# A change to a kernel

A Trainium2 kernel in Tile. Each change is traced through the code before it is run; then its result is given, and at the end why.

## The inputs

The reference program's inputs, by name, type and shape:

~~~text
L0_attn_x: float32 [8, 1024, 256]
L0_attn_Wg: float32 [384, 256]
L0_attn_Wi: float32 [384, 256]
L0_attn_conv_w: float32 [384, 1, 4]
L0_attn_conv_b: float32 [384]
L0_attn_lru_Wi: float32 [384, 384]
L0_attn_lru_bi: float32 [384]
L0_attn_lru_Wg: float32 [384, 384]
L0_attn_lru_bg: float32 [384]
L0_attn_lam: float32 [384]
L0_attn_Wo: float32 [256, 384]
L0_ffn_W_r: float32 [256, 256]
L0_ffn_W_k: float32 [256, 256]
L0_ffn_W_v: float32 [256, 256]
L0_ffn_mu_r: float32 [256]
L0_ffn_mu_k: float32 [256]
~~~

## The kernel

This version passes the check below. Parts that the changes do not touch are left out, as marked.

~~~python
from contextlib import ExitStack
import concourse.bass as bass
import concourse.tile as tile
from concourse import mybir
from concourse._compat import with_exitstack
from concourse.masks import make_identity
F32 = mybir.dt.float32
AF = mybir.ActivationFunctionType
ALU = mybir.AluOpType
P = 128
NT = 512
BLOCK = 32
X0 = BLOCK
K = 4
LN_EPS = 1e-5
BETA_EPS = 1e-6
HC = 3
DC = 2
COL_CONV_W = 0
COL_CONV_B = COL_CONV_W + K * HC
COL_BI = COL_CONV_B + HC
COL_BG = COL_BI + HC
COL_LAM = COL_BG + HC
COL_MU_R = COL_LAM + HC
COL_MU_K = COL_MU_R + DC
# ... lines 26 to 221 stand in the diff
def kernel_body(
    ctx: ExitStack,
    tc: tile.TileContext,
    x: bass.AP,
    params: bass.AP,
    w_g: bass.AP,
    w_i: bass.AP,
    lru_wi: bass.AP,
    lru_wg: bass.AP,
    w_o: bass.AP,
    w_r: bass.AP,
    w_k: bass.AP,
    w_v: bass.AP,
    out: bass.AP,
):
    nc = tc.nc
    B, S, D = x.shape
    TT = S // P
    HALVES = [slice(h * NT, (h + 1) * NT) for h in range(2)]
    assert S == 2 * NT
    const = ctx.enter_context(tc.tile_pool(name="const", bufs=1))
    psum = ctx.enter_context(tc.tile_pool(name="psum", bufs=1, space=bass.MemoryType.PSUM))
    def fixed(name, shape, dtype=F32):
        return const.tile([P] + shape, dtype, tag=name, name=name)
    par = fixed("par", [COLS])
    half_b = fixed("half_b", [2 * HC])
    mu_rest = fixed("mu_rest", [2 * DC])
    ident = fixed("ident", [P])
    ln_eps = fixed("ln_eps", [1])
    beta_eps = fixed("beta_eps", [1])
    xt = fixed("xt", [TT, D])
    sides = [fixed(f"side{n}", [TT, D]) for n in range(2)]
    mvs = [fixed(f"mv{n}", [TT, nc.vector.BN_AGGR_DIM]) for n in range(3)]
    st = fixed("st", [TT, nc.vector.BN_STATS_DIM])
    stds = [fixed(f"std{n}", [TT]) for n in range(2)]
    xnT = fixed("xnT", [DC, X0 + S])
    mixes = {"k": fixed("xk", [DC, S]), "r": fixed("xr", [DC, S])}
# ... lines 259 to 262 left out
    xsum = fixed("xsum", [4, NT])
    ysum = fixed("ysum", [4, NT])
    r_parts = [fixed(f"rsum{n}", [NT]) for n in range(3)]
    def sums_for(which, s):
        if which == "r":
            own = list(r_parts)
        else:
            home = {"x": xsum, "y": ysum, "v": xsum, "k": sides[s % 2], "o": tr}[which]
            home = home if which in "xyv" else home.rearrange("p a b -> p (a b)")
            own = [home[:, i, :] if which in "xyv" else home[:, i * NT : (i + 1) * NT] for i in range(4)]
        if which in "kr":
            own = [own[0], mixes[which][:, 0, HALVES[1]], own[1], own[2]]
        return own
    def halves_for(which, s):
        if which == "x":
            return lambda c, h: xnT[:, c, X0 + h * NT : X0 + (h + 1) * NT]
# ... lines 279 to 282 left out
    def key_home(s):
        home = ysum.rearrange("p a b -> p (a b)") if s < B - 1 else xt.rearrange("p t d -> p (t d)")
        return home.rearrange("p (c s) -> p c s", s=S)
    fives = [fixed(f"five{n}", [NT]) for n in range(3)]
    banks = [psum.tile([P, NT], F32, tag=f"bank{n}", name=f"bank{n}") for n in range(8)]
    warm = fives[0].bitcast(mybir.dt.bfloat16)[:, 0:NT]
    free = list(range(8))
    five_next = [0]
    def take():
        return free.pop(0)
    def give(b):
        free.append(b)
    def column(c):
        return par[:, c : c + 1]
    def load_weight(engine, name, src):
        family, first = ROWS[name]
        engine.dma_start(families[family][:, :, first * P : first * P + src.shape[2]], src)
# ... lines 300 to 317 left out
    ROWS = {"i": ("u", 0), "g": ("u", HC), "lg": ("l", 0), "li": ("l", HC), **{n: (n, 0) for n in "krvo"}}
    families = {
        "u": fixed("w_u", [DC, 2 * HC * P]),
        "l": fixed("w_l", [HC, 2 * HC * P]),
        **{n: fixed(f"w_{n}", [DC, D]) for n in "krv"},
        "o": fixed("w_o", [HC, D]),
    }
    sums = {n: fixed(f"sum_{n}", [4, HC if n in "ul" else 1, P]) for n in families}
    def block(family, row, c):
        return families[family][:, c, row * P : (row + 1) * P]
    def rows_of(pair, apart):
        return (pair, pair + HC) if apart else (2 * pair, 2 * pair + 1)
    def halve(name):
        nc.gpsimd.tensor_scalar(families[name], families[name], 0.5, None, ALU.mult)
    def weight_sums(family, apart=False):
        order = "p c (r n m) -> p c r n m" if apart else "p c (n r m) -> p c r n m"
        pairs = families[family].rearrange(order, r=2, m=P)
        s = sums[family]
# ... lines 336 to 340 left out
    def product(b, weight, tokens, start=False):
        nc.tensor.matmul(banks[b], weight, tokens, start=start, stop=True, skip_group_check=True)
    def product_by_token(b, weight, tokens, start=False):
        for j in range(4):
            p = slice(j * P, (j + 1) * P)
            nc.tensor.matmul(
                banks[b][:, p],
# ... lines 348 to 351 left out
                skip_group_check=True,
# ... lines 353 to 359 left out
    era = ["early"]
    def at(t, f, *args, of=""):
        shown = args[1:] if f.__code__.co_varnames[:1] == ("s",) else args
        shown = ["LR"[a.start // NT] if isinstance(a, slice) else str(a) for a in shown]
        name = " ".join([of or era[0], f.__name__, *shown]).strip()
        if name in places:
            t = base[0] + places[name]
        steps.append((t, len(steps), f, args, name))
    def pe(f, *args, length=1):
        steps.append((clock[0], len(steps), f, args, ""))
        clock[0] += length
    def now():
        return clock[0]
    class Group:
        def __init__(self, name, family, pair, rows, chunk, tsum, out, third=None, by_token=False, finish=True):
# ... lines 375 to 378 left out
            self.name, self.family, self.pair, self.chunk, self.tsum = name, family, pair, chunk, tsum
            self.out, self.third = out, third
            self.bank = {}
        def at(self, t, f, *args):
            at(t, f, *args, of=self.name)
        def step(self, n):
            T, chunk, third = self.tsum, self.chunk, self.third
            S = [sums[self.family][:, i, self.pair, :] for i in range(4)]
            def A(r, c):
                return block(self.family, self.rows[r], c)
            bank = self.bank
            extra = 1 if third else 0
            def into(key, lhsT, rhs, new=False):
                if new:
                    bank[key] = take()
                self.product(bank[key], lhsT, rhs, start=new)
            def seed():
                bank["B"] = take()
                nc.scalar.copy(banks[bank["B"]], banks[bank["A"]])
            def five():
                self.five = fives[five_next[0] % 3]
                five_next[0] += 1
                nc.scalar.copy(self.five, banks[bank["C"]])
            def fork_c():
                nc.vector.tensor_tensor(banks[bank["C"]], banks[bank["B"]], self.five, ALU.add)
            def fork_d():
                if third:
                    bank["D"] = take()
                    self.d = self.view(banks[bank["D"]])
                else:
                    self.d = self.out(1, 1, None, self.view(self.five))
                nc.vector.tensor_tensor(
                    self.d, self.view(banks[bank["B"]]), self.view(self.five), ALU.add
                )
            def late():
                self.out(1, 1, self.d, self.d)
            def evict(key, r, h):
                self.out(r, h, self.view(banks[bank[key]]))
                give(bank[key])
            t = now()
            if n == 1:
                pe(into, "A", A(0, 0), chunk(0, 0), True)
                pe(into, "C", S[0], T[0], True)
                self.at(t + 1.1, seed)
                self.at(t + 2.1, five)
            elif n == 2:
                pe(into, "A", A(0, 1), chunk(1, 0))
# ... lines 426 to 429 left out
                self.at(now() + 0.1, fork_c)
            elif n == 3:
                pe(into, "B", S[2], T[1])
                pe(into, "C", S[3], chunk(1, 1))
                if third:
                    pe(into, "C", A(0, 2), third(1))
                self.at(t + 1.1, fork_d)
                self.at(now() + 0.1, evict, "C", 0, 1)
                if self.finish:
                    self.at(t + 2.0, late)
            elif n == 4:
                pe(into, "B", A(1, 1), T[3])
                if third:
                    pe(into, "B", A(1, 2), third(0))
                self.at(now() + 0.1, evict, "B", 1, 0)
            else:
                pe(into, "D", A(1, 2), third(1))
                self.at(now() + 0.1, evict, "D", 1, 1)
    def plain(name, family, pair, chunk, chunks, out):
        def one(r, h):
            b = held[r, h] = take()
            for c in range(chunks):
                product(b, block(family, 2 * pair + r, c), chunk(c, h), start=(c == 0))
        def evict(r, h):
            b = held.pop((r, h))
            out(r, h, banks[b])
            give(b)
        held = {}
        for h in range(2):
# ... lines 459 to 464 stand in the diff
            m = (2 * gi + r) % HC
            if 2 * gi + r < HC:
                dst = u[:, m, K - 1 + h * NT : K - 1 + (h + 1) * NT]
                if src is not None and spare is None:
                    nc.scalar.copy(dst, src)
            else:
                dst = g[:, m, HALVES[h]]
                if src is not None:
                    nc.scalar.activation(dst, src, AF.Gelu)
            return dst
        return place
    def l_out(row, h, src):
        m = row % HC
        dst, b = (tr, HC) if row < HC else (ti, 0)
        nc.scalar.activation(
            dst[:, m, HALVES[h]], src, AF.Tanh, bias=half_b[:, b + m : b + m + 1], scale=0.5
        )
# ... lines 482 to 493 left out
    def l_group(s, gi):
        rows = rows_of(gi, s == B - 1)
        return Group(
            f"{'own ' if s == B - 1 else ''}l{gi}",
# ... lines 498 to 505 left out
    def k_group(s):
        ka = key_home(s)
        done = [0, 0]
        def place(r, h, src, spare=None):
            dst = ka[:, r, HALVES[h]]
            if src is not None:
                nc.scalar.activation(dst, src, AF.Relu)
# ... lines 513 to 515 left out
            return dst
        return Group("k", "k", 0, (0, 1), halves_for("k", s), sums_for("k", s), place)
    def quadrant(s, r, h):
        return sides[s % 2][:, 4 * h : 4 * h + 4, r * P : (r + 1) * P]
    def r_group(s):
        def place(r, h, src, spare=None):
            dst = quadrant(s, r, h)
            if src is not None:
                nc.scalar.activation(dst, src, AF.Tanh, scale=0.5)
            return dst
# ... lines 526 to 545 left out
    def load(s, t, n):
        nc.sync.dma_start(
            xt[:, t : t + n, :],
            x[s, t * P : (t + n) * P, :].rearrange("(t p) d -> p t d", p=P),
        )
    def load_for_squares(s):
        n = P // BLOCK
        for i in range(n):
            rows = x[s, i * S // n : (i + 1) * S // n, :].rearrange("(t c) d -> c t d", c=BLOCK)
            nc.sync.dma_start(xt[i * BLOCK : (i + 1) * BLOCK], rows)
    def stats(s, t, n):
        for a in range(t, t + n):
            nc.vector.bn_stats(st[:, a, :], xt[:, a, :])
        for a in range(t, t + n):
            nc.vector.bn_aggr(mvs[s % 3][:, a, :], st[:, a, :])
    def deviation(s, t=0, n=TT):
        nc.scalar.activation(
            stds[s % 2][:, t : t + n], mvs[s % 3][:, t : t + n, 1], AF.Sqrt, bias=ln_eps
        )
    def inverse(s, t, n):
        r, m = stds[s % 2][:, t : t + n], mvs[s % 3][:, t : t + n, 0]
        nc.vector.reciprocal(r, r)
        nc.vector.scalar_tensor_tensor(m, m, -1.0, r, ALU.mult, ALU.mult)
    def normalize(s, t, n, engine=None):
        for a in range(t, t + n):
            xa = xt[:, a, :]
            r, m = stds[s % 2][:, a : a + 1], mvs[s % 3][:, a, 0:1]
            if engine is nc.vector:
                nc.vector.tensor_scalar(xa, xa, r, m, ALU.mult, ALU.add)
            else:
                nc.scalar.activation(xa, xa, AF.Identity, bias=m, scale=r)
    def transposes(s, c, h):
        b = take()
        for t in range(4):
            nc.tensor.matmul(
                banks[b][:, t * P : (t + 1) * P],
                xt[:, 4 * h + t, c * P : (c + 1) * P],
                ident,
                is_transpose=True,
                start=(t == 0),
                stop=True,
                skip_group_check=True,
            )
        tbank[s, c, h] = b
    tbank = {}
    def put_transposed(s, c, h, engine=None):
        b = tbank.pop((s, c, h))
        dst = xnT[:, c, X0 + h * NT : X0 + (h + 1) * NT]
        if engine is nc.vector:
            nc.vector.tensor_copy(dst, banks[b])
        else:
            nc.scalar.copy(dst, banks[b])
        give(b)
    def squares(s, t):
        src = xt[:, t : t + 4, :].rearrange("p t (k e) -> p t k e", e=BLOCK)
        dst = turned_home()[:, :, t : t + 4, :].rearrange("p k t e -> p t k e")
# ... lines 602 to 605 left out
    def spread(s, i, j):
        n = P // BLOCK
        src = turned_home()[i * BLOCK : (i + 1) * BLOCK].rearrange("c (k j) t e -> c k j (t e)", k=DC)[:, :, j]
        dst = xnT[j * BLOCK : (j + 1) * BLOCK, :, X0 + i * S // n : X0 + (i + 1) * S // n]
        nc.sync.dma_start(dst, src)
    def token_sum(s, which, i):
        dst, half = sums_for(which, s), halves_for(which, s)
# ... lines 613 to 619 left out
    def token_sums(t, s, which):
        for i in range(4):
            at(t + i / 10, token_sum, s, which, i)
    MU = {"k": COL_MU_K, "r": COL_MU_R}
    def mix_before(which, c):
# ... lines 625 to 628 left out
    def mix(which, c):
        dst = mixes[which][:, c, :]
# ... lines 631 to 633 left out
    def by_token(w, lhs, t, chunks, b=None):
        if b is None:
            b = take()
        for j in range(2):
            for c in chunks:
                nc.tensor.matmul(
# ... lines 640 to 644 left out
                    skip_group_check=True,
# ... lines 646 to 652 left out
    def value(s, t):
        b = token_bank.pop(("v", t))
        o = sides[s % 2][:, t : t + 2, :]
        nc.vector.scalar_tensor_tensor(o, o, 1.0, two_tiles(b), ALU.add, ALU.mult)
        give(b)
    def add_x(s):
        rows = x[s].rearrange("(t p) d -> p t d", p=P)
# ... lines 660 to 662 left out
    def add_hawk(s, t, pieces=1):
        b = token_bank.pop(("o", s, t))
# ... lines 665 to 670 left out
        give(b)
    def out_rows(s, t, n):
        return out[s, t * P : (t + n) * P, :].rearrange("(t p) d -> p t d", p=P)
    def conv_first(m):
# ... lines 675 to 681 left out
    def conv_rest(m, k):
# ... lines 683 to 690 left out
    def decay(m):
        r = rate[:, m : m + 1]
        nc.scalar.activation(tr[:, m, :], tr[:, m, :], AF.Exp, bias=r, scale=r)
    def decay_square(m):
        nc.scalar.activation(q[:, m, :], tr[:, m, :], AF.Square)
    def decay_rest(m):
        nc.vector.tensor_scalar(q[:, m, :], q[:, m, :], -1.0, 1.0, ALU.mult, ALU.add)
    def beta(m):
        nc.scalar.activation(q[:, m, :], q[:, m, :], AF.Sqrt, bias=beta_eps)
    def gated_input(m, p=slice(0, S)):
        nc.vector.scalar_tensor_tensor(ti[:, m, p], ti[:, m, p], 1.0, y[:, m, p], ALU.add, ALU.mult)
    def scaled_input(m, p=slice(0, S)):
        nc.vector.scalar_tensor_tensor(ti[:, m, p], ti[:, m, p], 0.5, q[:, m, p], ALU.mult, ALU.mult)
    def recur(m, p=slice(0, S)):
        before = 0.0 if p.start == 0 else q[:, m, p.start - 1 : p.start]
        nc.vector.tensor_tensor_scan(q[:, m, p], tr[:, m, p], ti[:, m, p], before, ALU.mult, ALU.add)
    def gated_state(s, m, p=slice(0, S)):
        g = gs[s % 2]
        nc.vector.tensor_tensor(g[:, m, p], g[:, m, p], q[:, m, p], ALU.mult)
    def tp(s):
        for h in range(2):
            for c in range(DC):
                pe(transposes, s, c, h, length=0.5)
                at(now() + 0.1, put_transposed, s, c, h)
    def turned(t, s):
        for n in range(2):
            at(t + 2 * n, squares, s, 4 * n)
        for i in range(P // BLOCK):
            for j in range(P // BLOCK):
                at(t + 4 + i / 10 + j / 100, spread, s, i, j)
        if s + 1 < B:
            load_next(t + 5, s + 1)
    def load_next(t, s):
        at(t, load_for_squares, s)
        for a in range(TT):
            at(t + 12 + a, stats, s, a, 1)
    def values(s, t):
        pe(v_product, s, t, length=2)
        at(now() + 0.1, value, s, t)
        if t == TT - 2:
            at(now() + 1, add_x, s)
    def outs(s, t, pieces=1, add=0):
        if (s, t) == (B - 1, 0):
            pe(o_product, s, t, range(2), length=2)
            pe(o_product, s, t, range(2, HC))
        else:
            pe(o_product, s, t, length=3)
        at(max(add, now() + 0.1), add_hawk, s, t, pieces)
    def mixing(act, dve, which):
        for c in range(DC):
            at(act + 1.3 * c, mix_before, which, c)
            at(dve + 1.6 * c, mix, which, c)
    def chain(s, b, last):
        if s + 2 < B:
            at(b + 7.2, deviation, s + 2)
            at(b + 10, inverse, s + 2, 0, TT)
        for m in range(HC):
            at(b + [7.3, 8.5, 10.5][m], beta, m)
            at(b + [0.5, 1.7, 7.5][m], gated_input, m)
            at(b + [9, 13.2, 19][m], scaled_input, m)
            for h in range(2):
                at(b + [10.3, 15.2, 20.5][m] + 1.5 * h, recur, m, HALVES[h])
            at(b + (43 + m / 2 if last else 32.6 + m / 2), gated_state, s, m)
    def convolution(act, dve):
        for m in range(HC):
            at(act[m], conv_first, m)
            for k in range(1, K):
                at(dve[m] + 1.5 * (k - 1), conv_rest, m, k)
    def decays(b):
        for m in range(HC):
            at(b + [2.2, 2.3, 5.3][m], decay, m)
            at(b + [4, 6, 7][m], decay_square, m)
            at(b + [9.5, 10.5, 11.5][m], decay_rest, m)
    with tc.manual_schedule():
# ... lines 765 to 767 left out
        make_identity(nc, ident)
        for t in range(0, TT, 2):
            load(0, t, 2)
            if t == 2:
                load_weight(nc.scalar, "i", w_i)
                nc.scalar.dma_start(par, params)
                nc.scalar.preload_act_table(AF.Sqrt)
        load_weight(nc.sync, "g", w_g)
        load_weight(nc.sync, "k", w_k)
        load_weight(nc.sync, "r", w_r)
        load_weight(nc.sync, "lg", lru_wg)
        load_weight(nc.sync, "li", lru_wi)
        load_weight(nc.sync, "v", w_v)
        load_weight(nc.sync, "o", w_o)
        nc.gpsimd.memset(xnT[:, :, X0 - 1 : X0], 0.0)
        nc.gpsimd.memset(u[:, :, 0 : K - 1], 0.0)
        def busy(n):
            for _ in range(n):
# ... lines 786 to 817 stand in the diff
        token_sums(9, 0, "k")
        mixing(10, 12, "r")
        token_sums(16, 0, "r")
        at(8, halve, "v")
        at(1.5, weight_sums, "k")
        at(13, weight_sums, "r")
        at(30.0, weight_sums, "l")
        at(40, weight_sums, "v")
        at(41, weight_sums, "o")
        for n, f in enumerate(decay_rate()):
            def constant(n, f=f):
                f()
            at(45.7 + n / 100, constant, n)
        clock[0] = 0.0
        lgs = {}
        era[0] = ""
        for s in range(B):
            b = base[0] = now()
            first, last = s == 0, s == B - 1
            places.clear()
            places.update(PLACES["last" if last else ["first", "second", "middle"][min(s, 2)]])
            us = [u_group(s, n) for n in range(3)]
# ... lines 840 to 846 stand in the diff
                us[2].step(2)
                ks.step(1)
                us[1].step(3)
                us[2].step(3)
                ks.step(2)
                rs.step(1)
                us[1].step(4)
                us[2].step(4)
                ks.step(3)
                rs.step(2)
                ks.step(4)
                rs.step(3)
                rs.step(4)
            else:
                before = lgs[s - 1]
                os = o_group(s - 1)
                us[0].step(1)
                before.step(4)
                us[0].step(2)
                before.step(5)
                chain(s - 1, b, last)
                token_sums(b + 12, s, "r")
                us[1].step(1)
                ks.step(1)
                us[0].step(3)
                us[1].step(2)
                ks.step(2)
                us[0].step(4)
                us[2].step(1)
                us[1].step(3)
                ks.step(3)
                us[2].step(2)
                us[1].step(4)
                ks.step(4)
                rs.step(1)
                us[2].step(3)
                rs.step(2)
                us[2].step(4)
                rs.step(3)
            if first:
                convolution((8.2, 9.5, 20.3), (14.2, 20.2, 25.2))
                for t in range(TT):
                    at(b + 31 + t / 100, stats, 1, t, 1, of="second")
                at(b + 33, deviation, 1)
                at(b + 34, inverse, 1, 0, TT)
            else:
                start = b + 28
                convolution((b + 22, b + 25, b + 28), (start, start + 4.5, start + 9))
            if not last:
                for t in range(TT):
                    at(b + (36 if first else 20) + t, normalize, s + 1, t, 1)
                if not first:
                    turned(b + 28, s + 1)
            if first:
                for t in range(0, TT, 2):
                    values(s, t)
                token_sums(now() - 0.1, s, "y")
                ls[0].step(1)
                ls[0].step(2)
                ls[1].step(1)
            elif not last:
                token_sums(b + 36.5, s, "v")
                vs.step(1)
                rs.step(4)
                vs.step(2)
                token_sums(b + 41.5, s - 1, "o")
                os.step(1)
                vs.step(3)
                os.step(2)
                vs.step(4)
                at(now() + 1, add_x, s)
                token_sums(now() + 1.1, s, "y")
# ... lines 919 to 924 left out
            if not last:
                if first:
                    ls[0].step(3)
                    tp(1)
                    load_next(now() + 1, 2)
                late = 1.5
                token_sums(now() + late, s + 1, "x")
                mixing(now() + late + 0.5, now() + late + 3.5, "k")
                token_sums(now() + late + 6.7, s + 1, "k")
                mixing(now() + late + 3.1, now() + late + 6.7, "r")
                if not first:
# ... lines 936 to 939 left out
                decays(now())
# ... lines 941 to 947 left out
            else:
                token_sums(b + 36.5, s, "v")
# ... lines 950 to 952 left out
                at(b + 8, weight_sums, "l", True)
                token_sums(now(), s, "y")
# ... lines 955 to 958 left out
                at(now() + 1, add_x, s)
# ... lines 960 to 964 left out
                d = now()
# ... lines 966 to 974 left out
                e = now()
# ... lines 976 to 978 left out
                era[0] = "own"
                for t in range(0, TT, 2):
                    outs(s, t, 2)
                L, R = HALVES
                at(d - 4, decay, 0)
                at(d - 3, decay_square, 0)
                at(d - 2, decay_rest, 0)
                at(d + 8, decay, 1)
                at(d + 8.1, decay_square, 1)
                at(d + 8.5, decay_rest, 1)
                at(d + 10.2, beta, 0)
                at(d + 10.3, beta, 1)
                at(d + 17.2, decay, 2)
                at(d + 17.3, decay_square, 2)
                at(e - 1.5, decay_rest, 2)
                at(e + 0.2, beta, 2)
                at(d + 1.2, gated_input, 0)
                at(d + 11.3, scaled_input, 0)
                at(d + 15.16, recur, 0, L)
                at(d + 15.17, recur, 0, R)
                at(e + 0.4, gated_state, s, 0, L)
                at(e + 0.5, gated_state, s, 1, L)
                at(e + 2.0, gated_state, s, 0, R)
                at(e + 2.1, gated_state, s, 1, R)
                at(d + 9, gated_input, 1)
                at(d + 15.4, scaled_input, 1)
                at(d + 15.5, recur, 1)
                at(e - 0.5, gated_input, 2, L)
                at(e + 1.7, gated_input, 2, R)
                for p, t in ((L, 1.4), (R, 4.4)):
                    at(e + t, scaled_input, 2, p)
                    at(e + t + 0.1, recur, 2, p)
                    at(e + t + 0.2, gated_state, s, 2, p)
# ... lines 1012 to 1014 left out
def kernel(**inputs):
# ... lines 1016 to 1021 left out
    def transposed(w):
        w = w.T
        return _np.ascontiguousarray(w.reshape(-1, P, w.shape[1]).transpose(1, 0, 2))
    def columns(v):
        return v.reshape(-1, P).T
# ... lines 1027 to 1060 left out
~~~

## The check

Each version is built for the chip and then run in the instruction-level simulator with its race detector on. The run must end, and the outputs must be finite and agree with the reference within bounds. A version can fail by a data race, a semaphore race, a deadlock, NaN or inf, wrong values, a read of memory that it has not written, or a refusal by the build. The simulator fills memory that was never written with NaN and refuses most reads of bytes that still belong to an earlier tile. Tile gives a tile its slot at its first write; tiles of one tag take their slots in the order in which the code first writes them, while other ready work may be reordered; a deadlock over slots is found when the kernel is built.

## Change 1, to the kernel above

~~~diff
--- before.py
+++ after.py
@@ -26,196 +26,12 @@
 COLS = COL_MU_K + DC
 PLACES = {
     "first": {
-        "early weight_sums u": 0.0, "u0_0 evict 0 0": 2.36, "u0_0 evict 1 0": 3.49,
-        "early weight_sums k": 3.93, "early parameters": 3.98, "early weight_sums r": 3.99,
-        "early load 0 8": 4.0, "early mix_before k 0": 4.0, "early token_sum x 0": 4.88,
-        "early token_sum x 2": 5.16, "early mix_before k 1": 5.2, "early mix k 0": 6.32,
-        "u0_0 evict 0 1": 6.43, "early mix_before r 0": 7.11, "early token_sum x 1": 7.82,
-        "u0_0 evict 1 1": 8.36, "early mix k 1": 8.98, "u1 seed": 9.36, "conv_first 1": 10.05,
-        "early token_sum k 0": 10.48, "second stats 0 1": 10.52, "u2 seed": 11.39,
-        "second stats 1 1": 11.39, "early token_sum x 3": 11.65, "u1 five": 12.07,
-        "second stats 2 1": 12.26, "u2 five": 12.75, "early token_sum k 1": 12.81,
-        "second stats 3 1": 13.13, "u1 evict A 0 0": 13.44, "early token_sum k 2": 13.97,
-        "early mix_before r 1": 14.12, "u1 fork_c": 14.36, "early token_sum k 3": 15.13,
-        "second stats 4 1": 15.17, "conv_first 0": 15.35, "early halve v": 16.29, "u2 fork_c": 16.36,
-        "k seed": 17.36, "early mix r 0": 18.02, "u1 fork_d": 19.52, "u2 evict A 0 0": 19.54,
-        "early token_sum r 0": 19.68, "second stats 5 1": 20.32, "u1 evict C 0 1": 20.36,
-        "early weight_sums l": 20.85, "k five": 21.05, "u2 fork_d": 21.36, "conv_first 2": 21.73,
-        "second stats 6 1": 22.17, "u2 evict C 0 1": 23.07, "k evict A 0 0": 23.75,
-        "early constant 0": 24.44, "early mix r 1": 24.45, "u1 late": 24.7, "r seed": 25.37,
-        "k fork_c": 25.93, "early constant 1": 26.05, "early token_sum r 1": 26.09, "r five": 26.36,
-        "second stats 7 1": 26.73, "u2 late": 27.05, "early token_sum r 2": 27.26,
-        "u1 evict B 1 0": 27.73, "u2 evict B 1 0": 28.41, "early constant 2": 28.42,
-        "early token_sum r 3": 28.61, "early constant 3": 28.75, "k fork_d": 29.36,
-        "early weight_sums v": 29.77, "deviation": 30.59, "k late": 30.96, "inverse 0 8": 31.27,
-        "early weight_sums o": 31.64, "r fork_c": 32.27, "conv_rest 0 1": 32.88, "k evict B 1 0": 33.03,
-        "r fork_d": 34.36, "k evict C 0 1": 34.78, "conv_rest 0 2": 34.93, "conv_rest 1 1": 36.33,
-        "r evict A 0 0": 37.77, "conv_rest 0 3": 37.82, "r evict C 0 1": 38.44, "r evict B 1 0": 39.13,
-        "conv_rest 2 1": 39.31, "r late": 39.8, "normalize 0 1": 40.48, "token_sum y 0": 40.8,
-        "normalize 1 1": 41.18, "normalize 2 1": 41.88, "conv_rest 1 2": 41.95, "normalize 3 1": 42.58,
-        "normalize 4 1": 43.28, "conv_rest 2 2": 43.45, "normalize 5 1": 43.98, "normalize 6 1": 44.68,
-        "conv_rest 1 3": 44.93, "l0 seed": 45.24, "l0 five": 45.85, "conv_rest 2 3": 45.9,
-        "normalize 7 1": 46.3, "value 0": 46.89, "token_sum y 1": 46.89, "value 6": 47.56,
-        "token_sum y 2": 47.88, "l0 evict A 0 0": 48.22, "value 4": 48.3, "token_sum y 3": 49.02,
-        "l0 fork_c": 49.36, "value 2": 50.17, "early constant 4": 50.97, "add_x": 51.13,
-        "l1 seed": 51.13, "early constant 16": 51.15, "early constant 5": 51.34,
-        "early constant 6": 51.66, "l1 five": 51.82, "early constant 7": 51.99, "l0 fork_d": 52.36,
-        "early constant 8": 53.17, "early constant 9": 53.49, "early constant 10": 53.81,
-        "early constant 11": 54.14, "l0 evict C 0 1": 54.36, "early constant 12": 54.46,
-        "early constant 13": 54.78, "early constant 14": 54.94, "put_transposed 0 0": 54.96,
-        "early constant 15": 55.11, "early constant 17": 55.4, "put_transposed 1 0": 55.44,
-        "early constant 18": 55.58, "put_transposed 0 1": 56.01, "load_for_squares": 56.36,
-        "put_transposed 1 1": 56.69, "token_sum x 0": 56.86, "mix_before k 0": 57.38,
-        "token_sum x 2": 58.02, "l0 evict B 1 0": 58.6, "mix k 0": 59.18, "mix_before k 1": 59.4,
-        "l1 evict A 0 0": 60.63, "token_sum x 1": 60.68, "l1 fork_c": 61.36, "mix_before r 0": 61.43,
-        "token_sum k 0": 61.84, "mix k 1": 63.0, "l2 seed": 63.36, "l2 five": 64.36,
-        "token_sum x 3": 64.5, "l0 evict D 1 1": 65.05, "l1 fork_d": 65.36, "token_sum k 1": 65.67,
-        "mix_before r 1": 65.84, "stats 0 1": 66.17, "token_sum k 2": 66.83, "stats 1 1": 67.03,
-        "decay 0": 67.07, "stats 2 1": 67.9, "token_sum k 3": 67.99, "l1 evict C 0 1": 68.41,
-        "stats 3 1": 68.77, "decay_square 0": 69.21, "l2 evict A 0 0": 70.32, "l2 fork_c": 70.36,
-        "decay 1": 71.12, "mix r 0": 71.17, "l1 evict B 1 0": 72.47, "mix r 1": 72.66, "decay 2": 73.27,
-        "decay_rest 0": 74.16, "l1 evict D 1 1": 74.61, "l2 fork_d": 74.97, "decay_square 1": 75.41,
-        "stats 4 1": 75.77, "l2 evict C 0 1": 76.52, "stats 5 1": 76.64, "decay_square 2": 77.32,
-        "stats 6 1": 78.86, "stats 7 1": 79.73, "decay_rest 1": 81.18, "decay_rest 2": 85.65
     },
     "second": {
-        "token_sum r 0": -1.03, "token_sum r 1": 0.27, "gated_input 0": 1.43, "u0 seed": 2.43,
-        "token_sum r 2": 2.86, "u0 five": 3.11, "token_sum r 3": 4.02, "beta 0": 5.29,
-        "gated_input 1": 5.99, "u0 fork_c": 7.42, "l2 evict B 1 0": 8.02, "scaled_input 0": 8.22,
-        "u0 evict A 0 0": 8.82, "u1 seed": 9.5, "l2 evict D 1 1": 10.18, "recur 0 L": 10.45,
-        "u1 five": 10.98, "k seed": 11.67, "gated_input 2": 11.91, "k five": 12.35, "u0 fork_d": 13.33,
-        "recur 0 R": 14.14, "beta 1": 14.53, "u1 fork_c": 15.59, "u0 evict C 0 1": 15.76,
-        "scaled_input 1": 16.4, "u1 evict A 0 0": 16.44, "k evict A 0 0": 17.12, "beta 2": 17.81,
-        "k fork_c": 17.82, "gated_state 0": 18.62, "u0 evict B 1 0": 19.03, "u2 seed": 19.72,
-        "scaled_input 2": 20.05, "u2 five": 20.4, "deviation": 21.08, "conv_first 0": 21.46,
-        "u1 fork_d": 21.48, "token_sum o 0": 21.48, "recur 1 L": 22.64, "u1 evict C 0 1": 22.81,
-        "conv_first 1": 23.49, "k fork_d": 24.09, "conv_first 2": 24.83, "recur 2 L": 24.9,
-        "k late": 26.18, "u2 fork_c": 26.36, "k evict C 0 1": 27.0, "inverse 0 8": 27.17,
-        "recur 1 R": 27.54, "normalize 0 1": 28.79, "recur 2 R": 28.98, "r seed": 29.49,
-        "k evict B 1 0": 30.16, "gated_state 1": 30.43, "u2 fork_d": 31.86, "token_sum v 2": 31.86,
-        "r five": 31.96, "normalize 1 1": 32.64, "gated_state 2": 33.01, "normalize 2 1": 33.34,
-        "r fork_c": 34.31, "token_sum v 0": 34.31, "u2 evict A 0 0": 35.13, "conv_rest 0 1": 35.2,
-        "u1 evict B 1 0": 35.81, "u2 evict C 0 1": 36.49, "r fork_d": 36.69, "token_sum v 1": 36.69,
-        "r evict A 0 0": 37.17, "conv_rest 0 2": 37.84, "v seed": 38.36, "normalize 3 1": 39.04,
-        "token_sum o 1": 39.32, "v five": 39.74, "squares 0": 39.9, "normalize 4 1": 40.42,
-        "token_sum v 3": 40.48, "normalize 5 1": 41.11, "v evict A 0 0": 41.36, "token_sum o 2": 41.63,
-        "normalize 6 1": 41.81, "v fork_c": 42.36, "normalize 7 1": 42.51, "token_sum o 3": 42.78,
-        "u2 evict B 1 0": 43.2, "squares 4": 43.37, "o seed": 44.02, "o five": 44.7,
-        "conv_rest 0 3": 44.78, "spread 0 0": 44.94, "spread 0 1": 45.01, "spread 0 2": 45.08,
-        "spread 0 3": 45.15, "spread 1 0": 45.22, "spread 1 1": 45.29, "spread 1 2": 45.36,
-        "r evict B 1 0": 45.38, "spread 1 3": 45.43, "spread 2 0": 45.5, "r evict C 0 1": 46.05,
-        "v fork_d": 46.27, "token_sum y 0": 46.43, "r late": 46.74, "v evict C 0 1": 47.06,
-        "u1 late": 47.41, "conv_rest 1 1": 47.86, "u2 late": 48.09, "o fork_c": 49.36,
-        "conv_rest 2 1": 49.93, "spread 2 1": 49.94, "spread 2 2": 50.08, "spread 2 3": 50.32,
-        "spread 3 0": 50.55, "spread 3 1": 50.78, "spread 3 2": 51.0, "spread 3 3": 51.23,
-        "conv_rest 1 2": 51.33, "load_for_squares": 51.47, "o fork_d": 52.81, "conv_rest 2 2": 53.61,
-        "l0 seed": 54.36, "conv_rest 1 3": 55.11, "l0 five": 55.36, "mix_before k 0": 56.5,
-        "conv_rest 2 3": 56.6, "mix_before k 1": 57.58, "o evict A 0 0": 57.87, "token_sum y 1": 57.87,
-        "v evict B 1 0": 58.56, "mix_before r 0": 58.61, "token_sum y 2": 58.88,
-        "l0 evict A 0 0": 59.78, "token_sum y 3": 60.02, "l0 fork_c": 60.36, "mix_before r 1": 60.58,
-        "o evict C 0 1": 61.16, "token_sum x 0": 61.18, "token_sum x 2": 62.34, "l1 seed": 62.36,
-        "v late": 63.5, "token_sum x 1": 64.3, "l0 fork_d": 64.36, "l1 five": 64.47, "stats 0 1": 65.17,
-        "add_x": 65.47, "mix k 0": 65.89, "l0 evict C 0 1": 66.36, "decay 0": 67.3, "stats 1 1": 67.39,
-        "token_sum x 3": 67.39, "stats 2 1": 68.26, "token_sum k 0": 68.55, "l0 evict B 1 0": 68.64,
-        "stats 3 1": 69.13, "decay_square 0": 69.44, "mix k 1": 69.86, "l1 evict A 0 0": 70.55,
-        "l1 fork_c": 71.36, "token_sum k 1": 71.52, "stats 4 1": 72.17, "l0 evict D 1 1": 72.36,
-        "token_sum k 2": 72.68, "stats 5 1": 73.03, "l2 seed": 73.36, "mix r 0": 73.85,
-        "decay 1": 74.05, "token_sum k 3": 75.34, "l1 fork_d": 75.36, "l2 five": 75.39,
-        "decay_square 1": 76.07, "stats 6 1": 76.17, "mix r 1": 76.89, "l1 evict C 0 1": 77.36,
-        "decay 2": 78.3, "decay_rest 0": 78.39, "decay_rest 1": 79.2, "l2 evict A 0 0": 79.64,
-        "l2 fork_c": 80.36, "decay_square 2": 80.44, "stats 7 1": 81.17, "decay_rest 2": 81.89,
-        "l1 evict B 1 0": 82.36, "l1 evict D 1 1": 83.36, "l2 fork_d": 84.36, "l2 evict C 0 1": 94.36
     },
     "middle": {
-        "token_sum r 0": -1.17, "gated_input 0": -0.0, "beta 0": 0.33, "token_sum r 1": 1.42,
-        "u0 seed": 1.56, "beta 1": 2.24, "scaled_input 0": 2.58, "u0 five": 3.47, "token_sum r 2": 4.01,
-        "beta 2": 4.15, "recur 0 L": 5.17, "u0 evict A 0 0": 5.38, "u0 fork_c": 6.63,
-        "token_sum r 3": 6.63, "l2 evict B 1 0": 7.56, "recur 0 R": 7.79, "l2 evict D 1 1": 9.16,
-        "gated_input 1": 9.32, "u1 seed": 9.96, "k seed": 10.64, "gated_input 2": 10.75,
-        "u1 five": 11.32, "k five": 12.01, "scaled_input 1": 12.17, "u0 fork_d": 13.6,
-        "deviation": 14.19, "gated_state 0": 14.4, "u0 evict C 0 1": 14.57, "u1 evict A 0 0": 15.25,
-        "u1 fork_c": 15.83, "conv_first 0": 15.93, "token_sum o 0": 15.99, "scaled_input 2": 17.15,
-        "k evict A 0 0": 17.28, "u0 evict B 1 0": 18.36, "k fork_c": 18.58, "conv_first 1": 19.19,
-        "recur 1 L": 19.38, "u2 seed": 20.53, "recur 2 L": 20.84, "u2 five": 21.21, "u1 fork_d": 22.29,
-        "u1 evict C 0 1": 22.36, "inverse 0 8": 23.1, "conv_first 2": 23.19, "k fork_d": 23.47,
-        "recur 1 R": 24.27, "k late": 24.53, "normalize 0 1": 25.21, "recur 2 R": 25.73,
-        "k evict C 0 1": 25.91, "u2 fork_c": 27.18, "normalize 1 1": 27.71, "gated_state 1": 27.98,
-        "k evict B 1 0": 28.41, "gated_state 2": 29.4, "r seed": 30.19, "token_sum v 0": 30.82,
-        "r five": 30.87, "u2 fork_d": 31.36, "normalize 2 1": 31.55, "token_sum v 2": 31.98,
-        "normalize 3 1": 32.26, "normalize 4 1": 32.95, "squares 0": 33.12, "token_sum v 1": 33.14,
-        "token_sum o 1": 34.19, "r fork_c": 34.36, "u2 evict A 0 0": 34.76, "conv_rest 0 1": 34.97,
-        "u1 evict B 1 0": 35.33, "u2 evict C 0 1": 36.0, "r fork_d": 36.44, "token_sum v 3": 36.44,
-        "r evict A 0 0": 36.69, "normalize 5 1": 37.36, "conv_rest 0 2": 37.59, "v seed": 38.36,
-        "normalize 6 1": 39.04, "token_sum o 2": 39.08, "v five": 39.74, "conv_rest 0 3": 40.23,
-        "normalize 7 1": 40.42, "u2 evict B 1 0": 41.11, "token_sum o 3": 41.72, "r evict B 1 0": 41.79,
-        "v fork_c": 42.36, "r evict C 0 1": 42.47, "token_sum y 0": 42.87, "r late": 43.14,
-        "squares 4": 43.16, "o seed": 43.82, "o five": 44.5, "conv_rest 1 1": 44.57,
-        "spread 0 0": 44.74, "spread 0 1": 44.81, "spread 0 2": 44.87, "spread 0 3": 44.94,
-        "spread 1 0": 45.01, "spread 1 1": 45.08, "spread 1 2": 45.15, "u1 late": 45.18,
-        "spread 1 3": 45.22, "spread 2 0": 45.29, "u2 late": 45.86, "v fork_d": 46.06,
-        "conv_rest 2 1": 46.86, "v evict A 0 0": 48.34, "o fork_c": 49.36, "spread 2 1": 49.85,
-        "conv_rest 1 2": 49.93, "spread 2 2": 49.95, "spread 2 3": 50.1, "spread 3 0": 50.34,
-        "spread 3 1": 50.57, "spread 3 2": 50.8, "spread 3 3": 51.02, "load_for_squares": 51.26,
-        "v evict C 0 1": 51.33, "o fork_d": 52.12, "conv_rest 2 2": 52.92, "l0 seed": 54.36,
-        "conv_rest 1 3": 54.42, "l0 five": 55.36, "conv_rest 2 3": 55.91, "mix_before k 0": 56.29,
-        "o evict A 0 0": 57.4, "token_sum y 1": 57.4, "mix_before k 1": 57.51, "v evict B 1 0": 58.2,
-        "token_sum y 2": 58.56, "mix_before r 0": 58.74, "token_sum y 3": 59.72,
-        "l0 evict A 0 0": 59.96, "l0 fork_c": 60.36, "mix_before r 1": 60.76, "token_sum x 0": 60.88,
-        "o evict C 0 1": 61.16, "token_sum x 2": 62.04, "l1 seed": 62.36, "v late": 63.2,
-        "token_sum x 1": 64.0, "l1 five": 64.17, "l0 fork_d": 64.36, "add_x": 65.16, "mix k 0": 65.17,
-        "l0 evict C 0 1": 66.36, "mix k 1": 66.66, "decay 0": 67.3, "stats 0 1": 68.16,
-        "token_sum k 0": 68.16, "l0 evict B 1 0": 68.64, "stats 1 1": 69.03, "token_sum x 3": 69.32,
-        "decay_square 0": 69.44, "stats 2 1": 69.9, "token_sum k 1": 70.49, "l1 evict A 0 0": 70.55,
-        "stats 3 1": 70.77, "l1 fork_c": 71.5, "token_sum k 2": 71.65, "stats 4 1": 72.3,
-        "l0 evict D 1 1": 72.36, "token_sum k 3": 72.81, "stats 5 1": 73.17, "l2 seed": 73.36,
-        "mix r 0": 73.97, "decay 1": 74.05, "l2 five": 75.39, "l1 fork_d": 75.47,
-        "decay_square 1": 76.07, "mix r 1": 76.27, "l1 evict C 0 1": 77.36, "decay_rest 0": 77.77,
-        "decay 2": 78.3, "decay_rest 1": 78.58, "stats 6 1": 79.39, "l2 evict A 0 0": 79.64,
-        "l2 fork_c": 80.36, "decay_square 2": 80.44, "stats 7 1": 81.17, "decay_rest 2": 81.89,
-        "l1 evict B 1 0": 82.36, "l1 evict D 1 1": 83.36, "l2 fork_d": 84.36, "l2 evict C 0 1": 94.36
     },
     "last": {
-        "token_sum r 0": -1.17, "gated_input 0": -0.0, "beta 0": 0.33, "token_sum r 1": 1.42,
-        "u0 seed": 1.56, "beta 1": 2.24, "scaled_input 0": 2.58, "u0 five": 3.47, "token_sum r 2": 4.01,
-        "beta 2": 4.15, "recur 0 L": 5.17, "u0 evict A 0 0": 5.38, "u0 fork_c": 6.63,
-        "token_sum r 3": 6.63, "l2 evict B 1 0": 7.56, "recur 0 R": 7.79, "l2 evict D 1 1": 9.16,
-        "weight_sums l True": 9.24, "u1 seed": 9.96, "k seed": 10.64, "u1 five": 11.32, "k five": 12.01,
-        "u0 fork_d": 12.36, "gated_input 1": 13.17, "u0 evict C 0 1": 13.36, "conv_first 0": 14.19,
-        "gated_input 2": 14.59, "u1 evict A 0 0": 15.53, "u1 fork_c": 16.02, "k evict A 0 0": 16.36,
-        "scaled_input 1": 16.82, "k fork_c": 18.25, "u0 evict B 1 0": 18.36, "scaled_input 2": 19.05,
-        "conv_first 1": 19.19, "conv_rest 0 1": 20.48, "u2 seed": 20.53, "u2 five": 21.21,
-        "u1 fork_d": 21.97, "u1 evict C 0 1": 22.36, "conv_rest 0 2": 22.78, "u1 late": 23.05,
-        "conv_first 2": 23.73, "k fork_d": 24.28, "conv_rest 0 3": 25.08, "k late": 25.24,
-        "u2 evict A 0 0": 25.93, "u2 fork_c": 26.58, "k evict C 0 1": 26.61, "token_sum y 0": 26.74,
-        "conv_rest 1 1": 27.9, "k evict B 1 0": 28.4, "conv_rest 2 1": 29.39, "r seed": 30.18,
-        "r five": 30.86, "token_sum v 0": 30.88, "u2 fork_d": 31.36, "u1 evict B 1 0": 31.55,
-        "token_sum v 2": 32.05, "u2 late": 32.33, "u2 evict C 0 1": 33.0, "conv_rest 1 2": 33.2,
-        "r evict A 0 0": 33.69, "r fork_c": 34.42, "token_sum v 1": 34.42, "u2 evict B 1 0": 34.82,
-        "conv_rest 2 2": 35.2, "r fork_d": 36.69, "token_sum v 3": 36.69, "r evict C 0 1": 37.36,
-        "conv_rest 1 3": 37.84, "v seed": 38.36, "r late": 39.04, "conv_rest 2 3": 39.32,
-        "v five": 39.72, "r evict B 1 0": 40.4, "token_sum y 1": 40.81, "v evict A 0 0": 41.36,
-        "token_sum y 2": 41.96, "v fork_c": 42.36, "token_sum y 3": 43.12, "own l0 seed": 43.36,
-        "recur 1 L": 44.28, "own l0 five": 44.36, "v fork_d": 45.73, "v evict C 0 1": 46.52,
-        "recur 2 L": 47.33, "own l0 evict A 0 0": 48.36, "v late": 48.78, "own l0 fork_c": 49.59,
-        "v evict B 1 0": 50.38, "recur 1 R": 51.18, "add_x": 51.35, "own l1 seed": 51.36,
-        "own l1 five": 52.36, "own l0 fork_d": 53.36, "gated_state 0": 54.17,
-        "own l0 evict C 0 1": 55.36, "recur 2 R": 55.59, "own decay 0": 56.3, "gated_state 1": 57.05,
-        "own l0 evict B 1 0": 57.64, "own decay_square 0": 58.44, "gated_state 2": 58.47,
-        "own l1 evict A 0 0": 59.55, "own decay_rest 0": 59.9, "own l1 fork_c": 60.7,
-        "own beta 0": 62.37, "own l2 seed": 63.59, "own l2 five": 64.28, "own l1 fork_d": 64.36,
-        "own l0 evict D 1 1": 66.46, "own l1 evict C 0 1": 67.26, "own gated_input 0": 67.42,
-        "own decay 1": 68.2, "own scaled_input 0": 68.98, "own l1 evict B 1 0": 69.54,
-        "own decay_square 1": 70.34, "own recur 0 L": 70.55, "own l2 evict A 0 0": 71.45,
-        "own l1 evict D 1 1": 72.25, "own l2 fork_c": 72.36, "own decay_rest 1": 73.17,
-        "own gated_input 1": 73.97, "own gated_state 0 L": 75.38, "own beta 1": 75.61,
-        "own l2 fork_d": 76.36, "own scaled_input 1": 77.17, "own recur 1": 79.39,
-        "own l2 evict C 0 1": 79.86, "own l2 evict B 1 0": 80.66, "own decay 2": 81.46,
-        "own gated_input 2 L": 82.09, "own gated_state 1 L": 82.9, "own decay_square 2": 82.94,
-        "own gated_state 1 R": 83.69, "own l2 evict D 1 1": 84.03, "own decay_rest 2": 84.49,
-        "own gated_input 2 R": 85.29, "own recur 0 R": 86.1, "own beta 2": 86.94,
-        "own scaled_input 2 L": 88.34, "own recur 2 L": 89.28, "own gated_state 2 L": 90.86,
-        "own scaled_input 2 R": 91.66, "own gated_state 0 R": 92.45, "own recur 2 R": 93.25,
-        "own gated_state 2 R": 94.85
     },
 }
 @with_exitstack
@@ -459,6 +275,31 @@
             for r in range(2):
                 pe(one, r, h, length=chunks)
                 at(now() + 0.1, evict, r, h, of=name)
+    def plain_quarters(name, family, pair, out):
+        def quarter(r, f):
+            h, n = divmod(f, 2)
+            if n == 0:
+                held[r, h] = take()
+            p = slice(n * NT // 2, (n + 1) * NT // 2)
+            for c in range(DC):
+                nc.tensor.matmul(
+                    banks[held[r, h]][:, p],
+                    block(family, 2 * pair + r, c),
+                    xnT[:, c, X0 + f * NT // 2 : X0 + (f + 1) * NT // 2],
+                    start=(n == 0 and c == 0),
+                    stop=True,
+                    skip_group_check=True,
+                )
+        def evict(r, h):
+            b = held.pop((r, h))
+            out(r, h, banks[b])
+            give(b)
+        def step(f, r):
+            pe(quarter, r, f)
+            if f % 2:
+                at(now() + 0.1, evict, r, f // 2, of=name)
+        held = {}
+        return step
     def u_out(s):
         g = gs[s % 2]
         def place(gi, r, h, src, spare=None):
@@ -786,32 +627,62 @@
                 b = take()
                 nc.tensor.matmul(banks[b], warm[:, 0:P], warm, start=True, stop=True)
                 give(b)
-        def prepare(h):
-            stats(0, 4 * h, 2)
-            stats(0, 4 * h + 2, 2)
-            deviation(0, 4 * h, 4)
-            inverse(0, 4 * h, 4)
-            for t in range(4):
-                normalize(0, 4 * h + t, 1, nc.vector if t % 2 == 0 else None)
-        def turn(h):
-            for c in range(DC):
-                transposes(0, c, h)
-            for c in range(DC):
-                put_transposed(0, c, h, nc.vector if c else None)
+        def early_stats(f):
+            stats(0, 2 * f, 2)
+        def early_deviation(f):
+            deviation(0, 2 * f, 2)
+        def early_inverse(f):
+            inverse(0, 2 * f, 2)
+        def early_normalize(f, t):
+            normalize(0, 2 * f + t, 1, nc.vector if t else None)
+        def early_transposes(f):
+            b = tbank["early", f] = take()
+            for n in range(4):
+                c, t = divmod(n, 2)
+                nc.tensor.matmul(
+                    banks[b][:, n * P : (n + 1) * P],
+                    xt[:, 2 * f + t, c * P : (c + 1) * P],
+                    ident,
+                    is_transpose=True,
+                    start=(n == 0),
+                    stop=True,
+                    skip_group_check=True,
+                )
+        def early_put(f):
+            b = tbank.pop(("early", f))
+            dst = xnT[:, :, X0 + 2 * f * P : X0 + 2 * (f + 1) * P]
+            nc.scalar.copy(dst, banks[b].rearrange("p (c s) -> p c s", c=DC))
+            give(b)
+        def early_ready(t, f):
+            at(t, early_stats, f)
+            at(t + 0.1, early_deviation, f)
+            at(t + 0.2, early_inverse, f)
+            for n in range(2):
+                at(t + 0.3 + n / 10, early_normalize, f, n)
+        def early_turn(f):
+            pe(early_transposes, f, length=0.5)
+            at(now() + 0.1, early_put, f)
         def parameters():
             nc.vector.tensor_scalar(half_b, par[:, COL_BI : COL_BG + HC], 0.5, None, ALU.mult)
             nc.vector.tensor_scalar(
                 mu_rest, par[:, COL_MU_R : COL_MU_K + DC], -1.0, 1.0, ALU.mult, ALU.add
             )
-        busy(26)
-        prepare(0)
-        turn(0)
-        busy(4)
+        busy(15)
+        for f in range(2):
+            early_stats(f)
+            early_deviation(f)
+            early_inverse(f)
+            for n in range(2):
+                early_normalize(f, n)
+            if f == 0:
+                early_transposes(0)
+                early_put(0)
+                busy(2)
         places.update(PLACES["first"])
         at(0.02, parameters)
         at(1.0, weight_sums, "u")
-        at(0.05, prepare, 1)
-        at(3.99, turn, 1)
+        early_ready(0.1, 2)
+        early_ready(1.8, 3)
         at(4.5, load, 1, 0, TT)
         token_sums(4.05, 0, "x")
         mixing(4.2, 5.5, "k")
@@ -840,7 +711,12 @@
             ls = [l_group(s, n) for n in range(3)]
             ks, rs, vs = k_group(s), r_group(s), v_group(s)
             if first:
-                plain("u0_0", "u", 0, us[0].chunk, DC, us[0].out)
+                quarters = plain_quarters("u0_0", "u", 0, us[0].out)
+                for f in range(4):
+                    quarters(f, 0)
+                    if f < 3:
+                        early_turn(f + 1)
+                    quarters(f, 1)
                 us[1].step(1)
                 us[2].step(1)
                 us[1].step(2)
~~~

### Trace

1. The diff in order.
 - `PLACES`: all four dictionaries become empty, so `at` never replaces its `t`. This touches the emission time of every step named in them.
 - `plain_quarters` is added: matmuls into banks `held[r, h]`, 256 columns at a time, reading `xnT` and weights `u`.
 - `prepare` and `turn` go. `early_stats`, `early_deviation`, `early_inverse`, `early_normalize`, `early_transposes` and `early_put` come in, on two token tiles (256 tokens) for each f; `early_normalize` takes one tile per call. They touch `xt`, `st`, `mvs[0]`, `stds[0]`, one PSUM bank and `xnT`.
 - The prologue: `busy(15)`, f = 0 prepared and put, f = 1 only prepared, then `early_ready(0.1, 2)` and `early_ready(1.8, 3)`.
 - The main loop: `plain(...)` becomes four quarter rounds with `early_turn(f + 1)` in between.
 No new pool tag or fixed tile appears.

2. Shapes of the new transposes. `c, t = divmod(n, 2)` gives (0,0), (0,1), (1,0), (1,1). Each fp32 transpose writes 128 columns, so the four fill 512 fp32 columns, one 2 KiB bank. `banks[b].rearrange("p (c s) -> p c s", c=DC)` is [128, 2, 256]. The destination `xnT[:, :, X0 + 256f : X0 + 256(f+1)]` is also [128, 2, 256]. For f = 3 it ends at X0 + 1024, the tile's end. Shapes and order agree, and ScalarE may read PSUM.

3. Does `start=(n == 0 and c == 0)` lose a sum in `quarter`? For f = 0, r = 0: the c = 0 matmul starts the bank, clears its written bits, and writes columns 0..255. The c = 1 matmul adds there. For f = 1, columns 256..511 have clear bits, so c = 0 overwrites them and c = 1 adds. The Trainium skill's PSUM page gives this rule: `first_mm` clears bits over the bank, and a later matmul overwrites where a bit is clear. Row r = 1 takes another bank, and the transposes between the quarters take a third. f = 2 takes fresh banks with h = 1. The sums hold.

4. Bank ownership. Row 0 and row 1 each hold a bank for two quarters; `early_transposes` takes one more and `early_put` gives it. `evict` at h = 0 gives both back after their second quarter. Around the second pair at most a few of eight banks are held, before the groups for `us[1]` and `us[2]` start. `free.pop(0)` is not exhausted by the new steps.

5. Emission times. `pe` appends `(clock[0], len(steps), f, args, "")`; `at` appends `(t, len(steps), ...)`. The sorting lines (1012 to 1014) are left out. The tuple layout, and the old table's numbers alongside PE positions, show time as the key.
 With `clock[0] = 0.0`:
 - `quarters(0,0)` 0.0; transposes f = 1 at 1.0, `early_put` 1 at 1.6; `quarters(0,1)` 1.5, clock 2.5.
 - `quarters(1,0)` 2.5, evict 3.6; transposes f = 2 at 3.5, `early_put` 2 at 4.1; `quarters(1,1)` 4.0, evict 5.1, clock 5.0.
 - `quarters(2,0)` 5.0; transposes f = 3 at 6.0, `early_put` 3 at 6.6; `quarters(2,1)` 6.5.
 - `quarters(3,0)` 7.5, evict 8.6; `quarters(3,1)` 8.5, evict 9.6.
 Each quarter comes after its own put: f = 1 at 2.5 after 1.6, f = 2 at 5.0 after 4.1, f = 3 at 7.5 after 6.6. PE consumers of the u0_0 rows are satisfied.

6. Is each prepare emitted before its transpose? `early_ready(0.1, 2)` puts steps at 0.1 to 0.4, transposes at 3.5. `early_ready(1.8, 3)` puts steps at 1.8 to 2.2, transposes at 6.0. Both fine as such. Each `stds` and `mvs` slice covers tiles 2f and 2f+1, the ones normalized.

7. Who else touches `xt` between 2.2 and 6.0? The unchanged line `at(4.5, load, 1, 0, TT)` writes all eight tiles `xt[:, 0:8, :]` with sequence 1. Its name "early load 0 8" is no longer in `places`, so it stays at 4.5. The removed code had `at(3.99, turn, 1)` ahead of it. Now `early_transposes(3)` at 6.0 reads `xt[:, 6]` and `xt[:, 7]` after that load. Dependency tracking follows emission order, so the transpose waits for the load and reads raw tokens 768..1023 of sequence 1. That is a properly ordered read of the wrong data: finite, but wrong values in `xnT`, and no race.

8. Who else reads `xnT` early? `token_sums(4.05, 0, "x")` gives 4.05, 4.15, 4.25 and 4.35. `mixing(4.2, 5.5, "k")` gives `mix_before` at 4.2 and 5.5, `mix` at 5.5 and 7.1. Writers of `xnT` by 4.05: the `memset` of column X0 - 1, put 0 (tokens 0..255) and put 1 (tokens 256..511). Put 2 comes at 4.1 and put 3 at 6.6.
 Do the sums need the second half? `halves_for("x")` returns `xnT[:, c, X0 + h * NT : X0 + (h + 1) * NT]`. The bodies of `token_sum` and `mix_before` are left out. The sums are the two-by-two combinations of chunk and half used as T[0] to T[3], so they cannot all be made from h = 0. `mix` fills `mixes[which][:, c, :]`, all 1024 tokens, through `mix` at 5.5 for c = 0, also ahead of put 3.

9. Could anything else have filled tokens 768..1023 of `xnT` by then? `put_transposed` for sequence 0 is no longer called; `tp(1)` and `spread` belong to later sequences. `xnT` is a fixed tile with its own tag in a pool of one buffer, so no earlier tile supplies data. Those bytes hold the simulator's NaN when the sums and the mix take them.

10. Does the NaN get erased later? `xsum` and the mix `xk` feed the k and u groups of sequence 0; their matmuls carry NaN into whole output rows. The late put 3 is a write after those reads, so it waits for them and repairs nothing.

11. Forecast. Two faults follow from the emission order alone: consumers at 4.05 to 5.5 ahead of the put at 6.6, and the load at 4.5 ahead of the transposes at 6.0. The first is met earlier and draws on unwritten, NaN-filled columns of `xnT`; the second would only give finite wrong values. The expected report is NaN arising in the first token sums or mixes, with a report of an unwritten read as its close relative.

Verdict before the run: it produces NaN or inf (chance of passing: 4 in 100).

### Result

The version read memory that it had not written, or went out of bounds.

~~~text
RuntimeError: Attempt to read data for sbuf tensor xnT_76 (id: 21) accessed memory that's uninitialized
~~~

## Trying a fix

Step 8 of the trace found it: `xnT_76` in the message is the tile `xnT`, read from 4.05 while `early_put` 3 stands at 6.6. Step 7's load at 4.5 and, likely, `conv_first` at 8.2 and 9.5, ahead of evictions at 8.6 and 9.6, share the slip.

~~~diff
--- before.py
+++ after.py
@@ -684,7 +684,7 @@
         early_ready(0.1, 2)
         early_ready(1.8, 3)
-        at(4.5, load, 1, 0, TT)
-        token_sums(4.05, 0, "x")
-        mixing(4.2, 5.5, "k")
+        at(6.1, load, 1, 0, TT)
+        token_sums(6.65, 0, "x")
+        mixing(6.8, 7.2, "k")
         token_sums(9, 0, "k")
         mixing(10, 12, "r")
@@ -761,5 +761,5 @@
                 rs.step(3)
             if first:
-                convolution((8.2, 9.5, 20.3), (14.2, 20.2, 25.2))
+                convolution((9.7, 11.0, 21.8), (14.2, 20.2, 25.2))
                 for t in range(TT):
                     at(b + 31 + t / 100, stats, 1, t, 1, of="second")
~~~

Sums and mixes now follow the put at 6.6, and the load follows the transposes at 6.0. The last key mix, at 8.8, still precedes the key sums at 9, and the sums precede the u groups at 9.5. The convolution starts move by the 1.5 that the three `early_turn` steps between the quarters add to the clock, still ahead of their later taps. The remaining risk is a left-out body or a later sequence whose default times fail with the tables empty. Chance of passing: 77 in 100.

The patched version passed the check.

The run confirms that the patched order passes. The patch cures the fault and keeps the quarters. It gives up starting the first sums, mixes and load of sequence 1 as early. No run tested the moved `load` line or the `convolution` hunk alone, and the latter guesses at the left-out body of `conv_first`. That the read begins at 4.05 rests on the left-out `token_sum`. The patched version was not run on a chip.

## Why change 1 failed

The deciding rule comes from the code: steps are emitted by their time, and `at` changes a time only for a name in `places`, which is now empty. (The sort itself is left out.) A tracked dependency makes a reader wait only for writers emitted before it.

In the earlier passing kernel, `at(3.99, turn, 1)` wrote the whole second half before the first `mix_before`, placed at 4.0, and the sums, placed at 4.88 and later.

A chip would be harmed too: by the code's order, the readers would take whatever old bytes `xnT` held. Not run.

The trace in hindsight. The forecast put NaN first and the unwritten read only second, as its "close relative"; the simulator refused the unwritten read. The cause was right, and step 8 decided it with the sums at 4.05 against put 3 at 6.6 from step 5.

Step 6, "steps at 0.1 to 0.4", is false: the last normalize of f = 2 is at 0.1 + 0.3 + 0.1 = 0.5, still before 3.5. Step 11, "The expected report is NaN", is false: the report was an uninitialized access to `xnT`. Step 10's spread of NaN was therefore never reached. Its "whole output rows" is also too wide: in those matmuls a NaN in one token column of the moving operand reaches that column of every output partition, and no other column.

Step 8 rested on left-out bodies of `token_sum` and `mix_before`. The result settles that `xnT` is read unwritten, not by which of them. Step 7's second fault, the load at 4.5 before the transposes at 6.0, was not reached; the patched version lacks it, with the load at 6.1. The trace did not compare the evictions at 8.6 and 9.6 with `conv_first` at 8.2 and 9.5.

To carry over. When a producer in a manually timed schedule is split into later pieces, or its placement table is emptied, compute the time of each piece and compare it with every reader whose range takes in that piece and with every overwrite of its source. For a reader of the whole buffer, the last piece decides.
